# A change to a kernel

A Trainium2 kernel in Tile for eight cores. Each change is traced through the code before it is run; then its result is given, and at the end why.

## The reference

~~~python
import numpy as np
import jax
import jax.numpy as jnp
def _softmax(x, axis=-1):
    return jax.nn.softmax(x, axis=axis)
def _gelu(x):
    return jax.nn.gelu(x, approximate=True)
def _silu(x):
    return jax.nn.silu(x)
def _sigmoid(x):
    return jax.nn.sigmoid(x)
def _layernorm(x, axis=-1, eps=1e-05):
    m = jnp.mean(x, axis=axis, keepdims=True)
    v = jnp.var(x, axis=axis, keepdims=True)
    return (x - m) / jnp.sqrt(v + eps)
def _scatter_add(tgt, idx, src, axis=0):
    return tgt.at[idx].add(src)
def _segment_sum(src, seg, n):
    return jax.ops.segment_sum(src, seg, n)
kernel_name = 'mk_seq_postln_d1_jaxref_r4_e8eba2'
def setup_float32(seed: int=0):
    np.random.seed(seed)
    _w = jnp.asarray
    def _L0_attn_setup():
        import jax, jax.numpy as jnp
        import numpy as np
        B, N, D, BS = (2, 1024, 512, 64)
        def rms_norm(x):
            eps = jnp.asarray(jnp.finfo(x.dtype).eps, x.dtype)
            return x * jax.lax.rsqrt(jnp.mean(x * x, axis=-1, keepdims=True) + eps)
        def la_kernel(q, k, v, bs):
            b, n, d = q.shape
            T = n // bs
            qc = q.reshape(b, T, bs, d).transpose(1, 0, 2, 3)
            kc = k.reshape(b, T, bs, d).transpose(1, 0, 2, 3)
            vc = v.reshape(b, T, bs, d).transpose(1, 0, 2, 3)
            mask = jnp.tril(jnp.ones((bs, bs), q.dtype))
            def step(kv, qkv):
                qt, kt, vt = qkv
                s = jnp.einsum('bid,bjd->bij', qt, kt) * mask
                ot = jnp.einsum('bij,bjd->bid', s, vt) + jnp.einsum('bid,bde->bie', qt, kv)
                kv = kv + jnp.einsum('bjd,bje->bde', kt, vt)
                return (kv, ot)
            kv0 = jnp.zeros((b, d, d), q.dtype)
            _, o = jax.lax.scan(step, kv0, (qc, kc, vc))
            return o.transpose(1, 0, 2, 3).reshape(b, n, d)
        key = jax.random.key(0)
        ks = jax.random.split(key, 6)
        scale = 0.02
        x = jax.random.normal(ks[0], (B, N, D), jnp.float32)
        Wq = jax.random.normal(ks[1], (D, D), jnp.float32) * scale
        Wk = jax.random.normal(ks[2], (D, D), jnp.float32) * scale
        Wv = jax.random.normal(ks[3], (D, D), jnp.float32) * scale
        Wg = jax.random.normal(ks[4], (D, D), jnp.float32) * scale
        Wp = jax.random.normal(ks[5], (D, D), jnp.float32) * scale
        return {'x': x, 'Wq': Wq, 'Wk': Wk, 'Wv': Wv, 'Wg': Wg, 'Wp': Wp}
    _L0_attn_in = _L0_attn_setup()
    def _L0_ffn_setup():
        import jax, jax.numpy as jnp
        import numpy as np
        D_MODEL = 512
        D_EXPERT = 2048
        EPS = 1e-08
        def ternary_quant(w):
            scale = jnp.mean(jnp.abs(w)) + EPS
            q = jnp.clip(jnp.round(w / scale), -1.0, 1.0) * scale
            return w + jax.lax.stop_gradient(q - w)
        key = jax.random.key(0)
        k_x, k_up, k_gate, k_down = jax.random.split(key, 4)
        std_in = 1.0 / np.sqrt(D_MODEL)
        std_exp = 1.0 / np.sqrt(D_EXPERT)
        return {'x': jax.random.normal(k_x, (4, 512, D_MODEL), dtype=jnp.float32), 'W_up': jax.random.normal(k_up, (D_EXPERT, D_MODEL), dtype=jnp.float32) * std_in, 'W_gate': jax.random.normal(k_gate, (D_EXPERT, D_MODEL), dtype=jnp.float32) * std_in, 'W_down': jax.random.normal(k_down, (D_MODEL, D_EXPERT), dtype=jnp.float32) * std_exp}
    _L0_ffn_in = _L0_ffn_setup()
    _d = {'L0_attn_x': _L0_attn_in['x'], 'L0_attn_Wq': _L0_attn_in['Wq'], 'L0_attn_Wk': _L0_attn_in['Wk'], 'L0_attn_Wv': _L0_attn_in['Wv'], 'L0_attn_Wg': _L0_attn_in['Wg'], 'L0_attn_Wp': _L0_attn_in['Wp'], 'L0_ffn_W_up': _L0_ffn_in['W_up'], 'L0_ffn_W_gate': _L0_ffn_in['W_gate'], 'L0_ffn_W_down': _L0_ffn_in['W_down']}
    _x0 = _d['L0_attn_x']
    _d['L0_attn_x'] = jax.random.normal(jax.random.fold_in(jax.random.key(0), 1), (1, 4096, 512), dtype=_x0.dtype)
    del _x0
    return _d
def reference_float32(L0_attn_x, L0_attn_Wq, L0_attn_Wk, L0_attn_Wv, L0_attn_Wg, L0_attn_Wp, L0_ffn_W_up, L0_ffn_W_gate, L0_ffn_W_down):
    def _L0_attn_ref(x, Wq, Wk, Wv, Wg, Wp):
        import jax, jax.numpy as jnp
        import numpy as np
        B, N, D, BS = (2, 1024, 512, 64)
        def rms_norm(x):
            eps = jnp.asarray(jnp.finfo(x.dtype).eps, x.dtype)
            return x * jax.lax.rsqrt(jnp.mean(x * x, axis=-1, keepdims=True) + eps)
        def la_kernel(q, k, v, bs):
            b, n, d = q.shape
            T = n // bs
            qc = q.reshape(b, T, bs, d).transpose(1, 0, 2, 3)
            kc = k.reshape(b, T, bs, d).transpose(1, 0, 2, 3)
            vc = v.reshape(b, T, bs, d).transpose(1, 0, 2, 3)
            mask = jnp.tril(jnp.ones((bs, bs), q.dtype))
            def step(kv, qkv):
                qt, kt, vt = qkv
                s = jnp.einsum('bid,bjd->bij', qt, kt) * mask
                ot = jnp.einsum('bij,bjd->bid', s, vt) + jnp.einsum('bid,bde->bie', qt, kv)
                kv = kv + jnp.einsum('bjd,bje->bde', kt, vt)
                return (kv, ot)
            kv0 = jnp.zeros((b, d, d), q.dtype)
            _, o = jax.lax.scan(step, kv0, (qc, kc, vc))
            return o.transpose(1, 0, 2, 3).reshape(b, n, d)
        xn = rms_norm(x)
        q = jax.nn.silu(jnp.einsum('bnd,od->bno', xn, Wq))
        k = jax.nn.silu(jnp.einsum('bnd,od->bno', xn, Wk))
        v = jax.nn.silu(jnp.einsum('bnd,od->bno', xn, Wv))
        g = jax.nn.sigmoid(jnp.einsum('bnd,od->bno', xn, Wg))
        o = la_kernel(q, k, v, BS) * g
        return jnp.einsum('bnd,od->bno', o, Wp)
    def _L0_ffn_ref(x, W_up, W_gate, W_down):
        import jax, jax.numpy as jnp
        import numpy as np
        D_MODEL = 512
        D_EXPERT = 2048
        EPS = 1e-08
        def ternary_quant(w):
            scale = jnp.mean(jnp.abs(w)) + EPS
            q = jnp.clip(jnp.round(w / scale), -1.0, 1.0) * scale
            return w + jax.lax.stop_gradient(q - w)
        wu = ternary_quant(W_up)
        wg = ternary_quant(W_gate)
        wd = ternary_quant(W_down)
        up = jnp.einsum('bsd,ed->bse', x, wu)
        gate = jnp.einsum('bsd,ed->bse', x, wg)
        hidden = jax.nn.silu(up) * gate
        return jnp.einsum('bse,de->bsd', hidden, wd)
    x = L0_attn_x
    x = _layernorm(x + _L0_attn_ref(x, L0_attn_Wq, L0_attn_Wk, L0_attn_Wv, L0_attn_Wg, L0_attn_Wp), axis=-1)
    x = _layernorm(x + _L0_ffn_ref(x, L0_ffn_W_up, L0_ffn_W_gate, L0_ffn_W_down), axis=-1)
    return x
_drawn_inputs = setup_float32
def setup_float32(seed=0):
    import zlib
    import numpy as np
    out = dict(_drawn_inputs(seed))
    spreads = {}
    factors = {}
    for name, (base, spread) in spreads.items():
        noise = np.random.default_rng([zlib.crc32(name.encode()), seed]).standard_normal(out[name].shape)
        drawn = base * np.exp(spread * noise) if base else spread * noise
        out[name] = jnp.asarray(drawn.astype(out[name].dtype))
    for name, factor in factors.items():
        out[name] = (out[name] * factor).astype(out[name].dtype)
    return out
def setup_inputs():
    return {k: jnp.asarray(v).astype(jnp.bfloat16) for k, v in setup_float32(0).items()}
def reference(**inputs):
    out = reference_float32(**{k: v.astype(jnp.float32) for k, v in inputs.items()})
    return jax.tree.map(lambda v: v.astype(jnp.bfloat16), out)
~~~

## The kernel

This version passes the check below.

~~~python
from contextlib import ExitStack
import concourse.bass as bass
import concourse.tile as tile
from concourse import mybir
from concourse.bass_isa import ReduceOp as RED
from concourse.libnrt import PhysicalAddress, get_dma_mask_from_physical, logical_to_physical_core_id
AF = mybir.ActivationFunctionType
ALU = mybir.AluOpType
AX = mybir.AxisListType
ET = mybir.EngineType
F32 = mybir.dt.float32
BF16 = mybir.dt.bfloat16
I32 = mybir.dt.int32
MESH = ("core_a", "core_b", "hbm")
GROUPS = [list(range(8))]
RMS_EPS = 1.1920928955078125e-07
LN_EPS = 1e-5
Q_EPS = 1e-8
MAGIC = float(0x5F3759DF)
def input_shard_spec():
    return {
        "L0_attn_x": (None, MESH, None),
        "L0_attn_Wg": (("core_a", "core_b"), "hbm"),
        "L0_attn_Wp": (("core_a", "core_b"), "hbm"),
        "L0_ffn_W_up": (MESH, None),
        "L0_ffn_W_gate": (MESH, None),
        "L0_ffn_W_down": (None, MESH),
    }
def kernel(tc, ins, outs):
    nc = tc.nc
    x_d = ins["L0_attn_x"]
    out_d = outs[0]
    P = 128
    H = 256
    with (
        tc.sbuf_pool(name="sb", bufs=1) as sb,
        tc.sbuf_pool(name="wk", bufs=2) as wk,
        tc.psum_pool(name="ptp", bufs=2) as ptp,
        tc.psum_pool(name="pmm", bufs=6) as pmm,
        tc.manual_schedule(engines={ET.PE, ET.Activation, ET.DVE, ET.SP, ET.Pool}),
        ExitStack() as stack,
    ):
        def S(shape, dt, name, tag=None):
            return sb.tile(shape, dt, name=name, tag=tag or name)
        def mm_tile():
            return pmm.tile([P, 512], F32, name="mm")
        def tp_tile():
            return ptp.tile([P, 1024], BF16, name="tp")
        xT = S([P, 4, 512], BF16, "xT")
        wT = {n: S([P, 4, 512], BF16, f"w{n}T") for n in "kvq"}
        gp_nat = S([P, 2, 256], BF16, "gp_nat")
        g_loc = S([P, 264], BF16, "g_loc")
        p_loc = S([P, 256], BF16, "p_loc")
        ugT = S([P, 2, 4, 256], BF16, "ugT")
        dT = S([P, 2, 512], BF16, "dT")
        x_sb = S([P, 4, 512], BF16, "x_sb")
        xv = x_d[0].rearrange("(t p) d -> p t d", p=P)
        nc.sync.dma_start(out=x_sb[:, 0:2, :], in_=xv[:, 0:2, :])
        for c in (0, H):
            nc.sync.dma_start_transpose(out=wT["k"][:, :, c : c + H], in_=ins["L0_attn_Wk"][c : c + H, :])
        nc.sync.dma_start_transpose(out=xT[:, :, H:512], in_=x_d[0][H:512, :])
        nc.sync.dma_start_transpose(out=wT["v"][:, :, 0:H], in_=ins["L0_attn_Wv"][0:H, :])
        nc.sync.dma_start(out=x_sb[:, 2:4, :], in_=xv[:, 2:4, :])
        nc.sync.dma_start_transpose(out=wT["v"][:, :, H:512], in_=ins["L0_attn_Wv"][H:512, :])
        nc.sync.dma_start_transpose(out=wT["q"][:], in_=ins["L0_attn_Wq"][:, :])
        nc.sync.dma_start_transpose(out=ugT[:, 0], in_=ins["L0_ffn_W_up"][:, :])
        nc.sync.dma_start_transpose(out=ugT[:, 1], in_=ins["L0_ffn_W_gate"][:, :])
        nc.sync.dma_start_transpose(out=dT[:], in_=ins["L0_ffn_W_down"][:, :])
        warm = S([P, 512], BF16, "warm")
        nc.vector.memset(warm[:], 0.0)
        tiny = S([P, 1], F32, "tiny")
        nc.vector.memset(tiny[:], 1.0)
        tiny2 = S([P, 1], F32, "tiny2")
        nc.vector.memset(tiny2[:], 1.0)
        eps = S([P, 1], F32, "eps")
        nc.vector.memset(eps[:], LN_EPS)
        eps4 = S([P, 1], F32, "eps4")
        nc.vector.memset(eps4[:], 4.0 * LN_EPS)
        nc.scalar.activation(out=tiny[:], in_=tiny[:], func=AF.Silu)
        ident = S([P, P], BF16, "ident")
        nc.gpsimd.memset(ident[:], 1.0)
        nc.gpsimd.affine_select(out=ident[:], in_=ident[:], compare_op=ALU.is_equal, fill=0.0, base=0, pattern=[[1, P]], channel_multiplier=-1)
        ones = S([P, P], BF16, "ones")
        nc.vector.memset(ones[:], 1.0)
        cmask = S([P, 3 * P], BF16, "cmask")
        g_all = S([P, 8, 264], BF16, "g_all")
        p_all = S([P, 8, 2, P], BF16, "p_all")
        ug_loc = [S([P, 1024], BF16, f"ug_loc{i}") for i in range(2)]
        ug_all = [S([P, 8, 1024], BF16, f"ug_all{i}") for i in range(2)]
        dn_loc = S([P, 1024], BF16, "dn_loc")
        dn_all = S([P, 8, 1024], BF16, "dn_all")
        kv_loc = S([P, 2048], BF16, "kv_loc")
        kv_rcv = S([P, 2048], BF16, "kv_rcv")
        pf_loc = S([P, 2048], BF16, "pf_loc")
        pf_rcv = S([P, 2048], BF16, "pf_rcv")
        o_loc = [S([P, 512], BF16, f"o_loc{t}") for t in range(4)]
        o_rcv = [S([P, 7, 512], BF16, f"o_rcv{t}") for t in range(4)]
        nc.gpsimd.memset(cmask[:], 1.0)
        for b in (0, 2):
            nc.gpsimd.affine_select(out=cmask[:, b * P : (b + 1) * P], in_=cmask[:, b * P : (b + 1) * P], compare_op=ALU.is_ge, fill=0.0, base=0, pattern=[[1, P]], channel_multiplier=-1)
        nc.gpsimd.memset(pf_loc[:, 0:H], 0.0)
        def ln_mv(parts, mv=None):
            if mv is None:
                mv = wk.tile([P, 2], F32, name="mv")[:]
            st = wk.tile([P, len(parts), 6], F32, name="st", tag=f"st{len(parts)}")
            for j, z in enumerate(parts):
                nc.vector.bn_stats(out=st[:, j, :], in_=z)
            nc.vector.bn_aggr(out=mv, in_=st[:].rearrange("p a b -> p (a b)"))
            return mv
        def ln_rstd(mv, e):
            y = wk.tile([P, 1], F32, name="y")
            nc.scalar.activation(out=y[:], in_=mv[:, 1:2], func=AF.Abs_reciprocal_sqrt, bias=e[:])
            return y[:]
        def ln_nmr(mv, y):
            nb = wk.tile([P, 1], F32, name="nb")
            nc.vector.scalar_tensor_tensor(out=nb[:], in0=mv[:, 0:1], scalar=-1.0, in1=y, op0=ALU.mult, op1=ALU.mult)
            return nb
        def ln_dve(out, z, mv, y):
            nc.vector.tensor_scalar(out=out, in0=z, scalar1=mv[:, 0:1], scalar2=y, op0=ALU.subtract, op1=ALU.mult)
        def ln_act(out, z, nb, y):
            nc.scalar.activation(out=out, in_=z, func=AF.Identity, scale=y, bias=nb[:])
        def rsqrt2(y, var, e, t):
            w = wk.tile([P, 2], F32, name="rs_t")
            nc.vector.tensor_scalar(out=t, in0=var, scalar1=e, scalar2=None, op0=ALU.add)
            nc.vector.tensor_scalar(out=y.bitcast(I32), in0=t.bitcast(I32), scalar1=-0.5, scalar2=MAGIC, op0=ALU.mult, op1=ALU.add)
            for _ in range(2):
                nc.vector.tensor_tensor(out=w[:], in0=y, in1=y, op=ALU.mult)
                nc.vector.scalar_tensor_tensor(out=w[:], in0=w[:], scalar=-0.5, in1=t, op0=ALU.mult, op1=ALU.mult)
                nc.vector.scalar_tensor_tensor(out=y, in0=w[:], scalar=1.5, in1=y, op0=ALU.add, op1=ALU.mult)
        def tr4(dst_tile, srcs):
            for i, s in enumerate(srcs):
                nc.tensor.transpose(dst_tile[:, i * P : (i + 1) * P], s, ident[:])
        def evac(eng, out, in_):
            if eng == "a":
                nc.scalar.copy(out=out, in_=in_)
            else:
                nc.vector.tensor_copy(out=out, in_=in_)
        wps = mm_tile()
        def warm_up(n):
            for _ in range(n):
                nc.tensor.matmul(wps[:], lhsT=warm[:, 0:P], rhs=warm[:], start=True, stop=True)
        warm_up(5)
        ss = S([P, 4], F32, "ss")
        msq = S([P, 4], F32, "msq")
        rx = S([P, 4], F32, "rx")
        k_sb = S([P, 4, 512], BF16, "k_sb")
        v_sb = S([P, 4, 512], BF16, "v_sb")
        def x_sq(t):
            junk = wk.tile([P, 512], BF16, name="junk")
            nc.scalar.activation(out=junk[:], in_=x_sb[:, t, :], func=AF.Square, scale=512.0**-0.5, accum_out=ss[:, t : t + 1])
        def x_bn(t):
            st = wk.tile([P, 6], F32, name="st_x")
            mv = wk.tile([P, 2], F32, name="mv_x")
            nc.vector.bn_stats(out=st[:], in_=x_sb[:, t, :])
            nc.vector.bn_aggr(out=mv[:], in_=st[:])
            nc.vector.scalar_tensor_tensor(out=ss[:, t : t + 1], in0=mv[:, 0:1], scalar=mv[:, 0:1], in1=mv[:, 1:2], op0=ALU.mult, op1=ALU.add)
        def x_r(h):
            c = slice(2 * h, 2 * h + 2)
            rsqrt2(rx[:, c], ss[:, c], RMS_EPS, msq[:, c])
        dg = S([P, 512], BF16, "dg")
        rb = S([P, 512], BF16, "rb")
        xnT = S([P, 4, 512], BF16, "xnT")
        def x_rb(h):
            c = slice(h * H, (h + 1) * H)
            for t in (2 * h, 2 * h + 1):
                nc.vector.tensor_scalar(out=dg[:, t * P : (t + 1) * P], in0=ident[:], scalar1=rx[:, t : t + 1], scalar2=None, op0=ALU.mult)
            nc.gpsimd.partition_all_reduce(rb[:, c], dg[:, c], P, RED.add)
        def x_mul(h):
            c = slice(h * H, (h + 1) * H)
            for kd in range(4):
                nc.vector.tensor_tensor(out=xnT[:, kd, c], in0=xT[:, kd, c], in1=rb[:, c], op=ALU.mult)
        def silu(dst, t, ps):
            nc.scalar.activation(out=dst[:, t, :], in_=ps[:], func=AF.Silu, scale=rx[:, t : t + 1])
        def x_tr(t, n):
            for k in range(0, 4, n):
                tp = mm_tile()[:].bitcast(BF16) if t else tp_tile()
                for i in range(n):
                    nc.tensor.transpose(tp[:, i * P : (i + 1) * P], x_sb[:, t, (k + i) * P : (k + i + 1) * P], ident[:])
                nc.vector.tensor_copy(out=xT[:, k : k + n, t * P : (t + 1) * P], in_=tp[:, 0 : n * P].rearrange("p (k n) -> p k n", k=n))
        x_sq(0)
        x_sq(1)
        x_tr(0, 2)
        x_tr(1, 4)
        kp = [mm_tile() for _ in range(4)]
        def proj(nm, ps, t, lo, hi):
            for kd in range(4):
                nc.tensor.matmul(ps[:, lo:hi], lhsT=xT[:, kd, t * P : (t + 1) * P], rhs=wT[nm][:, kd, lo:hi], start=kd == 0, stop=kd == 3)
        for c in (0, H):
            for t in (0, 1):
                proj("k", kp[t], t, c, c + H)
        x_r(0)
        x_rb(0)
        for t in (2, 3):
            proj("k", kp[t], t, 0, 512)
        for t in (0, 1):
            silu(k_sb, t, kp[t])
        for i, n in enumerate("gp"):
            nc.scalar.dma_start(out=gp_nat[:, i, :], in_=ins[f"L0_attn_W{n}"][:, :])
        x_sq(2)
        x_bn(3)
        x_mul(0)
        x_r(1)
        x_rb(1)
        x_mul(1)
        vp = [mm_tile() for _ in range(4)]
        for t, c in ((0, 0), (1, 0), (2, 0), (0, H), (1, H), (3, 0), (2, H), (3, H)):
            proj("v", vp[t], t, c, c + H)
        for t in (0, 1):
            silu(v_sb, t, vp[t])
        for t in (2, 3):
            silu(k_sb, t, kp[t])
        for t in (2, 3):
            silu(v_sb, t, vp[t])
        kT = S([P, 4, 4, P], BF16, "kT", tag="wkT")
        nc.sync.dma_start_transpose(out=kT[:].rearrange("p t k n -> p (t k) n"), in_=k_sb[:].rearrange("p t d -> p (t d)"))
        gtp = tp_tile()
        tr4(gtp, [gp_nat[:, i, k * P : (k + 1) * P] for i in range(2) for k in range(2)])
        kva = S([P, 2048], BF16, "kva")
        def kv_half(h):
            for kd in range(4):
                ps = mm_tile()
                for t in (2 * h, 2 * h + 1):
                    nc.tensor.matmul(ps[:], lhsT=k_sb[:, t, kd * P : (kd + 1) * P], rhs=v_sb[:, t, :], start=t == 2 * h, stop=t == 2 * h + 1)
                sl = slice(kd * 512, (kd + 1) * 512)
                if h == 0:
                    nc.scalar.copy(out=kva[:, sl], in_=ps[:])
                else:
                    nc.vector.tensor_tensor(out=kv_loc[:, sl], in0=ps[:], in1=kva[:, sl], op=ALU.add)
        asum = S([P, 3], F32, "asum")
        junk_w = S([P, 2, 1024], BF16, "junk_w", tag="pf2")
        def abs_sum(i, w, on_act):
            out = asum[:, i : i + 1]
            w = w.rearrange("p a b -> p (a b)")
            if on_act:
                nc.scalar.activation(out=junk_w[:, i - 1], in_=w, func=AF.Abs, accum_out=out)
            else:
                nc.vector.tensor_reduce(out=out, in_=w, axis=AX.X, op=ALU.add, apply_absolute_value=True)
        nc.vector.memset(g_loc[:, 262:264], 0.0)
        nc.vector.tensor_copy(out=g_loc[:, 0:256], in_=gtp[:, 0:256])
        nc.vector.tensor_copy(out=p_loc[:], in_=gtp[:, 256:512])
        cc = stack.enter_context(tc.collective(
            replica_groups=GROUPS,
            shared_outs=[g_all[:], p_all[:], ug_all[0][:], ug_all[1][:], dn_all[:], kv_rcv[:], pf_rcv[:], *[o[:] for o in o_rcv]],
            sems=10,
        ))
        sem = list(cc.sems)
        def bcast(dst, src, s, **kw):
            inc = cc.remote_dma_broadcast_einops(dst, src, remote_sem=sem[s], **kw)
            cc.wait_inc(sem[s], inc, acquire=[dst])
        kv_half(0)
        kv_half(1)
        abs_sum(0, ugT[:, 0], False)
        abs_sum(1, ugT[:, 1], True)
        abs_sum(2, dT[:], True)
        bcast(kv_rcv[:], kv_loc[:], 1, rearrange="R p (S f) -> S p (R f)", sizes={"S": 8})
        nc.vector.tensor_copy(out=g_loc[:, 256:259], in_=asum[:])
        nc.vector.tensor_tensor(out=g_loc[:, 259:262], in0=asum[:], in1=g_loc[:, 256:259], op=ALU.subtract)
        bcast(g_all[:], g_loc[:], 0, repeat="R p f -> S p R f")
        p_inc = cc.remote_dma_broadcast_einops(p_all[:].rearrange("p r k o -> p r (k o)"), p_loc[:], remote_sem=sem[2], repeat="R p f -> S p R f")
        nc.gpsimd.tensor_scalar(out=tiny2[:], in0=tiny2[:], scalar1=1.0, scalar2=None, op0=ALU.mult)
        def tern(eng, dst, src, i):
            pos = wk.tile([P, 4, P], BF16, name="pos", tag=f"pos{eng is nc.gpsimd}")
            neg = wk.tile([P, 4, P], BF16, name="neg", tag=f"neg{eng is nc.gpsimd}")
            eng.tensor_scalar(out=pos[:], in0=src, scalar1=thr[:, i : i + 1], scalar2=None, op0=ALU.is_gt)
            eng.tensor_scalar(out=neg[:], in0=src, scalar1=nthr[:, i : i + 1], scalar2=None, op0=ALU.is_lt)
            eng.tensor_tensor(out=dst, in0=pos[:], in1=neg[:], op=ALU.subtract)
        qT = S([P, 4, 512], BF16, "qT")
        tg = S([P, 4, 512], BF16, "tg")
        def proj_t(i, ot):
            ps = mm_tile()
            for kd in range(4):
                w = wT["q"][:, kd, ot * P : (ot + 1) * P] if i == 0 else g_all[:, 2 * ot + kd // 2, (kd % 2) * P : (kd % 2 + 1) * P]
                nc.tensor.matmul(ps[:], lhsT=w, rhs=xnT[:, kd, :], start=kd == 0, stop=kd == 3)
            if i == 0:
                nc.scalar.activation(out=qT[:, ot, :], in_=ps[:], func=AF.Silu)
            else:
                nc.scalar.activation(out=tg[:, ot, :], in_=ps[:], func=AF.Tanh, scale=0.5)
        for ot in range(4):
            proj_t(0, ot)
        sps = [mm_tile(), mm_tile()]
        for kds in ((0, 1, 2), (3,)):
            for h in range(2):
                b = h * H
                for kd in kds:
                    nc.tensor.matmul(sps[h][:, 0:H], lhsT=kT[:, 2 * h, kd, :], rhs=qT[:, kd, b : b + H], start=kd == 0, stop=False)
                    nc.tensor.matmul(sps[h][:, H : H + P], lhsT=kT[:, 2 * h + 1, kd, :], rhs=qT[:, kd, b + P : b + H], start=False, stop=kd == 3)
        sh1 = S([P, 8, H], BF16, "sh1", tag="og0")
        sh2 = S([P, 8, H], BF16, "sh2", tag="wvT")
        kr = kv_rcv[:].rearrange("p (r f) -> p r f", r=8)
        pl = pf_loc[:].rearrange("p (r f) -> p r f", r=8)
        nc.vector.tensor_copy(out=sh1[:, 0], in_=kr[:, 0])
        nc.vector.tensor_tensor(out=sh1[:, 1:7], in0=kr[:, 1:7], in1=kr[:, 0:6], op=ALU.add)
        nc.vector.tensor_copy(out=pl[:, 1:3], in_=sh1[:, 0:2])
        nc.vector.tensor_tensor(out=sh2[:, 2:7], in0=sh1[:, 2:7], in1=sh1[:, 0:5], op=ALU.add)
        nc.vector.tensor_copy(out=pl[:, 3:5], in_=sh2[:, 2:4])
        nc.vector.tensor_tensor(out=pl[:, 5:6], in0=sh2[:, 4:5], in1=kr[:, 0:1], op=ALU.add)
        nc.vector.tensor_tensor(out=pl[:, 6:7], in0=sh2[:, 5:6], in1=sh1[:, 1:2], op=ALU.add)
        nc.vector.tensor_tensor(out=pl[:, 7:8], in0=sh2[:, 6:7], in1=sh2[:, 2:3], op=ALU.add)
        pf_inc = cc.remote_dma_broadcast_einops(pf_rcv[:], pf_loc[:], remote_sem=sem[2], rearrange="R p (S f) -> S p (R f)", sizes={"S": 8})
        cc.wait_inc(sem[2], p_inc + pf_inc, acquire=[pf_rcv[:], p_all[:]])
        sT = []
        for h in range(2):
            s = S([P, 3 * P], BF16, f"sT{h}")
            nc.vector.tensor_tensor(out=s[:], in0=sps[h][:, 0 : 3 * P], in1=cmask[:], op=ALU.mult)
            sT.append(s)
        for ot in range(3):
            proj_t(1, ot)
        sbp = mm_tile()
        nc.tensor.matmul(sbp[:, 0:48], lhsT=ones[:], rhs=g_all[:, :, 256:262], start=True, stop=True)
        ssw = S([P, 3], F32, "ssw")
        nc.vector.tensor_reduce(out=ssw[:], in_=sbp[:, 0:48].rearrange("p (r h c) -> p c r h", r=8, c=3), axis=AX.XY, op=ALU.add)
        scl = S([P, 3], F32, "scl")
        thr = S([P, 3], F32, "thr")
        nthr = S([P, 3], F32, "nthr")
        sgd = S([P, 1], F32, "sgd")
        nc.vector.tensor_scalar(out=scl[:], in0=ssw[:], scalar1=1.0 / 1048576.0, scalar2=Q_EPS, op0=ALU.mult, op1=ALU.add)
        nc.vector.tensor_scalar(out=thr[:], in0=scl[:], scalar1=0.5, scalar2=None, op0=ALU.mult)
        nc.vector.tensor_scalar(out=nthr[:], in0=scl[:], scalar1=-0.5, scalar2=None, op0=ALU.mult)
        nc.vector.tensor_tensor(out=sgd[:], in0=scl[:, 1:2], in1=scl[:, 2:3], op=ALU.mult)
        def ug_tern(eng, et):
            for i in range(2):
                tern(eng, ug_loc[et][:, i * 512 : (i + 1) * 512].rearrange("p (k e) -> p k e", k=4), ugT[:, i, :, et * P : (et + 1) * P], i)
            bcast(ug_all[et][:], ug_loc[et][:], 3 + et, repeat="R p f -> S p R f")
        ug_tern(nc.vector, 0)
        ug_tern(nc.gpsimd, 1)
        proj_t(1, 3)
        nc.scalar.activation(out=tiny[:], in_=tiny[:], func=AF.Abs_reciprocal_sqrt)
        og = S([P, 4, 512], BF16, "og", tag="kv_loc")
        pf2 = S([P, 2048], BF16, "pf2")
        po = {}
        def pv(h, *prs, e2s=(0, 1)):
            for pr in prs:
                if e2s[0] == 0:
                    po[h, pr] = mm_tile()
                ps = po[h, pr]
                for e2 in e2s:
                    et = 2 * pr + e2
                    c = e2 * H
                    nc.tensor.matmul(ps[:, c : c + H], lhsT=v_sb[:, 2 * h, et * P : (et + 1) * P], rhs=sT[h][:, 0:H], start=e2 == 0, stop=False)
                    nc.tensor.matmul(ps[:, c + P : c + H], lhsT=v_sb[:, 2 * h + 1, et * P : (et + 1) * P], rhs=sT[h][:, H : H + P], start=False, stop=False)
        def inter(h, pr):
            st = (pf_rcv, pf2)[h]
            ps = po[h, pr]
            for e2 in range(2):
                et = 2 * pr + e2
                c = e2 * H
                for kd in range(4):
                    nc.tensor.matmul(ps[:, c : c + H], lhsT=st[:, kd * 512 + et * P : kd * 512 + (et + 1) * P], rhs=qT[:, kd, h * H : (h + 1) * H], start=False, stop=e2 == 1 and kd == 3)
        def gate(h, pr):
            nc.vector.scalar_tensor_tensor(
                out=og[:, 2 * pr : 2 * pr + 2, h * H : (h + 1) * H],
                in0=tg[:, 2 * pr : 2 * pr + 2, h * H : (h + 1) * H],
                scalar=1.0,
                in1=po[h, pr][:].rearrange("p (e n) -> p e n", e=2),
                op0=ALU.add,
                op1=ALU.mult,
            )
        x1 = S([P, 4, 512], BF16, "x1")
        x1T = S([P, 4, 512], BF16, "x1T")
        zp = [None] * 4
        def out_proj(t, *ets):
            if 0 in ets:
                zp[t] = mm_tile()
            for et in ets:
                nc.tensor.matmul(zp[t][:], lhsT=og[:, et, t * P : (t + 1) * P], rhs=p_all[:, et // 2 :: 2, et % 2, :], start=et == 0, stop=et == 3)
        def resid(t, z=None):
            if z is None:
                z = wk.tile([P, 512], F32, name="z")[:]
            nc.vector.scalar_tensor_tensor(out=z, in0=x_sb[:, t, :], scalar=2.0, in1=zp[t][:], op0=ALU.mult, op1=ALU.add)
            return z
        def x1_tr(t, eng):
            tp = tp_tile()
            tr4(tp, [x1[:, t, kd * P : (kd + 1) * P] for kd in range(4)])
            evac(eng, x1T[:, :, t * P : (t + 1) * P], tp[:, 0:512].rearrange("p (k n) -> p k n", k=4))
        pv(0, 0, 1)
        for pr in range(2):
            inter(0, pr)
            gate(0, pr)
            c = slice(0, 512) if pr == 0 else slice(512, 2048)
            nc.vector.tensor_tensor(out=pf2[:, c], in0=pf_rcv[:, c], in1=kva[:, c], op=ALU.add)
        pv(1, 0)
        pv(1, 1, e2s=(0,))
        out_proj(0, 0, 1, 2, 3)
        out_proj(1, 0, 1, 2, 3)
        z0 = resid(0)
        mv0 = ln_mv([z0])
        y0 = ln_rstd(mv0, eps4)
        z1 = resid(1)
        nb0 = ln_nmr(mv0, y0)
        ln_act(x1[:, 0, :], z0, nb0, y0)
        pv(1, 1, e2s=(1,))
        inter(1, 0)
        gate(1, 0)
        mv1 = ln_mv([z1])
        y1 = ln_rstd(mv1, eps4)
        inter(1, 1)
        gate(1, 1)
        nb1 = ln_nmr(mv1, y1)
        ln_act(x1[:, 1, :], z1, nb1, y1)
        x1_tr(0, "d")
        out_proj(2, 0, 1)
        out_proj(3, 0, 1)
        out_proj(2, 2, 3)
        out_proj(3, 2, 3)
        x1_tr(1, "a")
        z23 = S([P, 2, 512], F32, "z23", tag="k_sb")
        mv23 = wk.tile([P, 2, 2], F32, name="mv23")
        y23 = wk.tile([P, 2], F32, name="y23")
        for i in range(2):
            resid(2 + i, z23[:, i])
        for i in range(2):
            ln_mv([z23[:, i]], mv23[:, i])
        nc.scalar.activation(out=y23[:], in_=mv23[:, :, 1], func=AF.Abs_reciprocal_sqrt, bias=eps4[:])
        nc.scalar.activation(out=tiny[:], in_=tiny[:], func=AF.Silu)
        for i in range(2):
            ln_dve(x1[:, 2 + i, :], z23[:, i], mv23[:, i], y23[:, i : i + 1])
        hT = [S([P, 4, 512], BF16, f"hT{i}", tag=n) for i, n in enumerate(("wkT", "wvT", "xT", "xnT"))]
        def ug_tiles(n):
            pu = mm_tile()
            if n <= H:
                return pu[:, 0:n], pu[:, n : 2 * n]
            return pu[:, 0:n], mm_tile()[:, 0:n]
        def ug_mm(pp, j, lo, hi, off=0):
            R, et = j % 8, j // 8
            for i, ps in enumerate(pp):
                for kd in range(4):
                    w = (i * 4 + kd) * P
                    nc.tensor.matmul(ps[:, off : off + hi - lo], lhsT=ug_all[et][:, R, w : w + P], rhs=x1T[:, kd, lo:hi], start=kd == 0, stop=kd == 3)
        def ug_act(pp, j, lo, hi):
            n = hi - lo
            gu, pg = pp
            su = wk.tile([P, 512], BF16, name="su")
            nc.scalar.activation(out=su[:, 0:n], in_=gu, func=AF.Silu, scale=scl[:, 0:1])
            nc.vector.scalar_tensor_tensor(out=hT[j // 4][:, j % 4, lo:hi], in0=pg, scalar=sgd[:], in1=su[:, 0:n], op0=ALU.mult, op1=ALU.mult)
        def up_gate(j, lo, hi):
            pp = ug_tiles(hi - lo)
            ug_mm(pp, j, lo, hi)
            ug_act(pp, j, lo, hi)
        NA = 8
        def a_blk(i, k, g):
            return hT[2 * (1 - k) + g][:, :, i * P : (i + 1) * P]
        def b_blk(k, n):
            c = (1 - k) * 512 + n * H
            return dn_all[:, :, c : c + H]
        A_SUM = [(7, (0, 1), (1, 1), ALU.subtract), (5, (0, 0), (0, 1), ALU.add), (1, (0, 0), (1, 1), ALU.add), (2, (1, 0), (1, 1), ALU.add), (6, (1, 0), (0, 0), ALU.subtract)]
        B_SUM = [(3, (0, 1), (1, 1), ALU.subtract), (4, (1, 0), (0, 0), ALU.subtract), (1, (0, 0), (1, 1), ALU.add), (7, (1, 0), (1, 1), ALU.add), (6, (0, 0), (0, 1), ALU.add)]
        sap = [S([P, 2, 8, P], BF16, f"sa{i}", tag=n) for i, n in enumerate(("k_sb", "x_sb", "pf_loc"))]
        sa = {r[0]: sap[i // 2][:, i % 2] for i, r in enumerate(A_SUM)}
        sbm = {r[0]: S([P, 8, H], BF16, f"sb{r[0]}", tag=n) for r, n in zip(B_SUM, ("qT", "tg", "v_sb", "kva", "pf2"))}
        def a_sum(i):
            m, p, q, op = A_SUM[i]
            for g in range(2):
                nc.vector.tensor_tensor(out=sa[m][:, 4 * g : 4 * g + 4], in0=a_blk(*p, g), in1=a_blk(*q, g), op=op)
        def b_sum(i):
            m, p, q, op = B_SUM[i]
            nc.vector.tensor_tensor(out=sbm[m][:], in0=b_blk(*p), in1=b_blk(*q), op=op)
        def st_a(m, k):
            if m in (3, 4):
                return a_blk(0 if m == 3 else 1, 0 if m == 3 else 1, k // 4)[:, k % 4, :]
            return sa[m][:, k]
        def st_b(m, k):
            if m in (2, 5):
                return b_blk(0 if m == 2 else 1, 0 if m == 2 else 1)[:, k, :]
            return sbm[m][:, k, :]
        pp = [ug_tiles(H), ug_tiles(H)]
        for c in (0, P):
            for j in (0, 1):
                ug_mm(pp[j], j, c, c + P, c)
        for j in (0, 1):
            ug_act(pp[j], j, 0, H)
        for j in range(2, NA - 1):
            up_gate(j, 0, H)
        x1_tr(2, "d")
        x1_tr(3, "a")
        up_gate(NA - 1, 0, H)
        for et in range(2):
            tern(nc.vector, dn_loc[:, et * 512 : (et + 1) * 512].rearrange("p (k e) -> p k e", k=4), dT[:, et].rearrange("p (k e) -> p k e", k=4), 2)
        bcast(dn_all[:], dn_loc[:], 5, repeat="R p f -> S p R f")
        for j in range(NA, 16):
            up_gate(j, 0, 512)
            if 10 <= j < 15:
                b_sum(j - 10)
        for j in range(NA):
            up_gate(j, H, 512)
            if j < 5:
                a_sum(j)
        def down(ps, t, lo, hi, first):
            for n, j in enumerate(range(16)):
                R, et = j % 8, j // 8
                nc.tensor.matmul(ps, lhsT=hT[j // 4][:, j % 4, t * P : (t + 1) * P], rhs=dn_all[:, R, et * 512 + lo : et * 512 + hi], start=first and n == 0, stop=n == 15)
        nc.scalar.activation(out=tiny[:], in_=tiny[:], func=AF.Abs_reciprocal_sqrt)
        def strassen(m):
            ps = mm_tile()
            for k in range(8):
                nc.tensor.matmul(ps[:, 0:H], lhsT=st_a(m, k), rhs=st_b(m, k), start=k == 0, stop=k == 7)
            return ps[:, 0:H]
        ov = out_d[0].rearrange("(r t p) d -> t p r d", r=8, p=P)
        def send(t):
            s = sem[6 + t]
            for arm in tc.SwitchCoreId([ET.Pool, ET.SP], n=512):
                rank = arm.logical % 8
                phys = [logical_to_physical_core_id(arm.logical - rank + r, node_id_4=arm.node_id_4, trn_type="TRN2") for r in range(8)]
                masks = [get_dma_mask_from_physical(phys[r], phys[0]) for r in range(8)]
                if rank == 0:
                    nc.sync.dma_start(out=ov[t][:, 0, :], in_=o_loc[t][:])
                    cc.wait_inc(s, sum(m.bit_count() for m in masks[1:]), acquire=[o_rcv[t][:]])
                    nc.sync.dma_start(out=ov[t][:, 1:8, :], in_=o_rcv[t][:])
                else:
                    to = PhysicalAddress.from_phys(phys[0], node_id=arm.node_id_4)
                    cc.remote_dma(o_rcv[t][:, rank - 1, :], o_loc[t][:], remote_sem=s, pid=to.pnc, routing_id=to.rid, dma_engine_mask=masks[rank])
        za = wk.tile([P, 512], F32, name="z")
        zb = wk.tile([P, 512], F32, name="z")
        za1, za2, zb1, zb2 = za[:, 0:H], za[:, H:512], zb[:, 0:H], zb[:, H:512]
        def acc(out, a, b, op=ALU.add):
            nc.vector.tensor_tensor(out=out, in0=a, in1=b, op=op)
        def finish(t, z):
            mv = ln_mv([z])
            y = ln_rstd(mv, eps)
            ln_dve(o_loc[t][:], z, mv, y)
            send(t)
        m = strassen(3)
        acc(za2, x1[:, 0, H:512], m)
        acc(zb2, x1[:, 1, H:512], m)
        m = strassen(4)
        acc(za1, x1[:, 0, 0:H], m)
        acc(zb1, x1[:, 1, 0:H], m)
        m = strassen(5)
        acc(za1, za1, m, ALU.subtract)
        acc(za2, za2, m)
        m = strassen(1)
        acc(za1, za1, m)
        acc(zb2, zb2, m)
        m = strassen(7)
        acc(za1, za1, m)
        finish(0, za[:])
        m = strassen(2)
        acc(zb1, zb1, m)
        acc(zb2, zb2, m, ALU.subtract)
        m = strassen(6)
        acc(zb2, zb2, m)
        finish(1, zb[:])
        ps = mm_tile()
        down(ps[:], 2, 0, 512, True)
        z = wk.tile([P, 512], F32, name="z")
        acc(z[:], ps[:], x1[:, 2, :])
        finish(2, z[:])
        C = 384
        zc = wk.tile([P, C], F32, name="zc")
        ps = mm_tile()
        down(ps[:, 0:C], 3, 0, C, True)
        acc(zc[:], ps[:, 0:C], x1[:, 3, 0:C])
        ps = mm_tile()
        nc.tensor.matmul(ps[:, 0 : 512 - C], lhsT=ident[:], rhs=x1[:, 3, C:512], start=True, stop=False)
        down(ps[:, 0 : 512 - C], 3, C, 512, False)
        mv = ln_mv([zc[:], ps[:, 0 : 512 - C]])
        zd = wk.tile([P, 512 - C], F32, name="zd")
        nc.vector.tensor_scalar(out=zd[:], in0=ps[:, 0 : 512 - C], scalar1=mv[:, 0:1], scalar2=None, op0=ALU.subtract)
        y = ln_rstd(mv, eps)
        nc.scalar.activation(out=o_loc[3][:, C:512], in_=zd[:], func=AF.Copy, scale=y)
        ln_dve(o_loc[3][:, 0:C], zc[:], mv, y)
        send(3)
~~~

## The check

Each version is built for the chip and then run in the instruction-level simulator with its race detector on. The run must end, and the outputs must be finite and agree with the reference within bounds. A version can fail by a data race, a semaphore race, a deadlock, NaN or inf, wrong values, a read of memory that it has not written, or a refusal by the build. The simulator fills memory that was never written with NaN and refuses most reads of bytes that still belong to an earlier tile. Tile gives a tile its slot at its first write; tiles of one tag take their slots in the order in which the code first writes them, while other ready work may be reordered; a deadlock over slots is found when the kernel is built. The race detector takes semaphore waits and drains, with what follows from them, as order. Queue order serves between TensorE's matmuls and transposes, except in the row-tile case below; on another engine it does not order a compute instruction's write after an earlier compute instruction's read, whatever the distance. It also counts as data races, when nothing orders them, two engines on one PSUM bank and 32-partition quadrant, reads included; two matmuls from different row tiles of one tiling mode into one bank and quadrant; and two Pool instructions in which different Q7 cores both read or both write the same 16 partitions, the cores being counted from each operand's start partition. A wait on an engine's compute instruction covers its earlier compute instructions. Most reads of SBUF or PSUM bytes last written under another tensor's name are refused, padding included.

## Change 1, to the kernel above

~~~diff
--- before.py
+++ after.py
@@ -323,6 +323,9 @@
             bcast(ug_all[et][:], ug_loc[et][:], 3 + et, repeat="R p f -> S p R f")
         ug_tern(nc.vector, 0)
         ug_tern(nc.gpsimd, 1)
+        for et in range(2):
+            tern(nc.gpsimd, dn_loc[:, et * 512 : (et + 1) * 512].rearrange("p (k e) -> p k e", k=4), dT[:, et].rearrange("p (k e) -> p k e", k=4), 2)
+        bcast(dn_all[:], dn_loc[:], 5, repeat="R p f -> S p R f")
         proj_t(1, 3)
         nc.scalar.activation(out=tiny[:], in_=tiny[:], func=AF.Abs_reciprocal_sqrt)
         og = S([P, 4, 512], BF16, "og", tag="kv_loc")
@@ -437,6 +440,75 @@
             ug_mm(pp, j, lo, hi)
             ug_act(pp, j, lo, hi)
         NA = 8
+        def acc(out, a, b, op=ALU.add):
+            nc.vector.tensor_tensor(out=out, in0=a, in1=b, op=op)
+        PAIRS = ((9, 10), (12, 13))
+        wsum = [S([P, 4, 2, 2, P], BF16, f"ws{i}", tag=n) for i, n in enumerate(("x_sb", "wqT"))]
+        xsum = S([P, 4, 2, H], BF16, "xsum", tag="qT")
+        def w_blk(pi, r, k):
+            j = PAIRS[pi][r]
+            return ug_all[j // 8][:, j % 8, :].rearrange("p (i k e) -> p i k e", i=2, k=4)[:, :, 2 * k : 2 * k + 2, :]
+        def x_blk(k, h):
+            return x1T[:, 2 * k : 2 * k + 2, h * H : (h + 1) * H]
+        def w_sums(eng, pi):
+            s = [wsum[pi][:, n] for n in range(4)]
+            eng.tensor_tensor(out=s[0], in0=w_blk(pi, 1, 0), in1=w_blk(pi, 1, 1), op=ALU.add)
+            eng.tensor_tensor(out=s[1], in0=s[0], in1=w_blk(pi, 0, 0), op=ALU.subtract)
+            eng.tensor_tensor(out=s[2], in0=w_blk(pi, 0, 0), in1=w_blk(pi, 1, 0), op=ALU.subtract)
+            eng.tensor_tensor(out=s[3], in0=w_blk(pi, 0, 1), in1=s[1], op=ALU.subtract)
+        def x_sums():
+            t = [xsum[:, n] for n in range(4)]
+            acc(t[0], x_blk(0, 1), x_blk(0, 0), ALU.subtract)
+            acc(t[1], x_blk(1, 1), t[0], ALU.subtract)
+            acc(t[2], x_blk(1, 1), x_blk(0, 1), ALU.subtract)
+            acc(t[3], t[1], x_blk(1, 0), ALU.subtract)
+        def pair(pi, j):
+            def prod(m):
+                ps = mm_tile()
+                a = {1: w_blk(pi, 0, 0), 2: w_blk(pi, 0, 1), 3: wsum[pi][:, 3], 4: w_blk(pi, 1, 1), 5: wsum[pi][:, 0], 6: wsum[pi][:, 1], 7: wsum[pi][:, 2]}[m]
+                b = {1: x_blk(0, 0), 2: x_blk(1, 0), 3: x_blk(1, 1), 4: xsum[:, 3], 5: xsum[:, 0], 6: xsum[:, 1], 7: xsum[:, 2]}[m]
+                for i in range(2):
+                    for k in range(2):
+                        nc.tensor.matmul(ps[:, i * H : (i + 1) * H], lhsT=a[:, i, k, :], rhs=b[:, k, :], start=k == 0, stop=k == 1)
+                return ps[:]
+            def out_a(c):
+                su = wk.tile([P, 512], BF16, name="su")
+                nc.scalar.activation(out=su[:, 0:H], in_=c[:, 0:H], func=AF.Silu, scale=scl[:, 0:1])
+                return su
+            def out_v(r, h, c, su):
+                j = PAIRS[pi][r]
+                nc.vector.scalar_tensor_tensor(out=hT[j // 4][:, j % 4, h * H : (h + 1) * H], in0=c[:, H:512], scalar=sgd[:], in1=su[:, 0:H], op0=ALU.mult, op1=ALU.mult)
+            uu = S([P, 2, 512], F32, f"uu{pi}", tag=("kv_loc", "pf_loc")[pi])
+            cx = S([P, 2, 512], F32, f"cx{pi}", tag=("og0", "k_sb")[pi])
+            u2, u3, c11, c22 = uu[:, 0], uu[:, 1], cx[:, 0], cx[:, 1]
+            s1 = wk.tile([P, 512], F32, name="z")[:]
+            p1 = prod(1)
+            nc.scalar.copy(out=s1, in_=p1)
+            p2 = prod(2)
+            acc(c11, s1, p2)
+            s00 = out_a(c11)
+            p6 = prod(6)
+            acc(u2, s1, p6)
+            p5 = prod(5)
+            out_v(0, 0, c11, s00)
+            c12 = s1
+            acc(c12, u2, p5)
+            pp = ug_tiles(512)
+            ug_mm(pp, j, 0, 512)
+            p7 = prod(7)
+            p4 = prod(4)
+            p3 = prod(3)
+            ug_act(pp, j, 0, 512)
+            acc(u3, u2, p7)
+            acc(c22, u3, p5)
+            s11 = out_a(c22)
+            acc(u3, u3, p4)
+            s10 = out_a(u3)
+            out_v(1, 1, c22, s11)
+            acc(c12, c12, p3)
+            s01 = out_a(c12)
+            out_v(1, 0, u3, s10)
+            out_v(0, 1, c12, s01)
         def a_blk(i, k, g):
             return hT[2 * (1 - k) + g][:, :, i * P : (i + 1) * P]
         def b_blk(k, n):
@@ -444,16 +516,16 @@
             return dn_all[:, :, c : c + H]
         A_SUM = [(7, (0, 1), (1, 1), ALU.subtract), (5, (0, 0), (0, 1), ALU.add), (1, (0, 0), (1, 1), ALU.add), (2, (1, 0), (1, 1), ALU.add), (6, (1, 0), (0, 0), ALU.subtract)]
         B_SUM = [(3, (0, 1), (1, 1), ALU.subtract), (4, (1, 0), (0, 0), ALU.subtract), (1, (0, 0), (1, 1), ALU.add), (7, (1, 0), (1, 1), ALU.add), (6, (0, 0), (0, 1), ALU.add)]
-        sap = [S([P, 2, 8, P], BF16, f"sa{i}", tag=n) for i, n in enumerate(("k_sb", "x_sb", "pf_loc"))]
-        sa = {r[0]: sap[i // 2][:, i % 2] for i, r in enumerate(A_SUM)}
-        sbm = {r[0]: S([P, 8, H], BF16, f"sb{r[0]}", tag=n) for r, n in zip(B_SUM, ("qT", "tg", "v_sb", "kva", "pf2"))}
+        sa = {}
+        sbm = {}
         def a_sum(i):
             m, p, q, op = A_SUM[i]
             for g in range(2):
                 nc.vector.tensor_tensor(out=sa[m][:, 4 * g : 4 * g + 4], in0=a_blk(*p, g), in1=a_blk(*q, g), op=op)
-        def b_sum(i):
+        def b_sum(eng, i):
             m, p, q, op = B_SUM[i]
-            nc.vector.tensor_tensor(out=sbm[m][:], in0=b_blk(*p), in1=b_blk(*q), op=op)
+            sbm[m] = S([P, 8, H], BF16, f"sb{m}", tag=("tg", "v_sb", "kva", "pf2", "qT")[i])
+            eng.tensor_tensor(out=sbm[m][:], in0=b_blk(*p), in1=b_blk(*q), op=op)
         def st_a(m, k):
             if m in (3, 4):
                 return a_blk(0 if m == 3 else 1, 0 if m == 3 else 1, k // 4)[:, k % 4, :]
@@ -473,13 +545,17 @@
         x1_tr(2, "d")
         x1_tr(3, "a")
         up_gate(NA - 1, 0, H)
-        for et in range(2):
-            tern(nc.vector, dn_loc[:, et * 512 : (et + 1) * 512].rearrange("p (k e) -> p k e", k=4), dT[:, et].rearrange("p (k e) -> p k e", k=4), 2)
-        bcast(dn_all[:], dn_loc[:], 5, repeat="R p f -> S p R f")
-        for j in range(NA, 16):
-            up_gate(j, 0, 512)
-            if 10 <= j < 15:
-                b_sum(j - 10)
+        for pi in range(2):
+            w_sums(nc.gpsimd, pi)
+        x_sums()
+        up_gate(8, 0, 512)
+        pair(0, 11)
+        pair(1, 14)
+        up_gate(15, 0, 512)
+        for i in range(5):
+            b_sum(nc.gpsimd, i)
+        sap = [S([P, 2, 8, P], BF16, f"sa{i}", tag=n) for i, n in enumerate(("k_sb", "x_sb", "pf_loc"))]
+        sa.update({r[0]: sap[i // 2][:, i % 2] for i, r in enumerate(A_SUM)})
         for j in range(NA):
             up_gate(j, H, 512)
             if j < 5:
@@ -511,8 +587,6 @@
         za = wk.tile([P, 512], F32, name="z")
         zb = wk.tile([P, 512], F32, name="z")
         za1, za2, zb1, zb2 = za[:, 0:H], za[:, H:512], zb[:, 0:H], zb[:, H:512]
-        def acc(out, a, b, op=ALU.add):
-            nc.vector.tensor_tensor(out=out, in0=a, in1=b, op=op)
         def finish(t, z):
             mv = ln_mv([z])
             y = ln_rstd(mv, eps)
~~~

### Trace

1. Hunks in order.
 - (a) The `dn_loc` ternarisation and the `sem[5]` broadcast move up after `ug_tern(nc.gpsimd, 1)`, and the engine becomes Pool.
 - (b) `acc` moves up. New tiles are `wsum` (tags `x_sb`, `wqT`), `xsum` (tag `qT`), `uu` (tags `kv_loc`, `pf_loc`), `cx` (tags `og0`, `k_sb`) and `s1` (wk `z`). `pair` makes seven products for blocks (9,10) and (12,13).
 - (c) `sa` and `sbm` become lazy, `b_sum` takes an engine, and its tags are reordered.
 - (d) The loop over j = 8..15 becomes 8, pair(0, 11), pair(1, 14), 15; then `b_sum` runs on Pool and `sap` is allocated.
 - (e) The old `acc` is removed.

2. Hunk (a). Does the earlier `tern` read something unready? `thr`/`nthr` column 2 are written by DVE before `ug_tern`, and `dT` arrived early because `abs_sum(2, dT[:], True)` reads it. Pool's pos/neg tags keep shape [P,4,P] with 2 bufs. The removed block's `bcast` takes its `wait_inc(sem[5], inc, acquire=[dst])` with it. `sem[5]` still has one broadcast and one wait, and every core runs the same order 3, 4, 5. All operands are in SBUF, so GpSimd's lack of PSUM access is respected. How `wait_inc` picks its engine is not printed.

3. Space and tags. `wsum` is 4·2·2·128·2 = 4096 B, and `x_sb` and `wqT` are 4·512·2 = 4096 B. `xsum` is 4·2·256·2 = 4096 B, equal to `qT`. `uu` and `cx` are 2·512·4 = 4096 B, equal to their tags. No tag is new, so no growth.
 - Order by tag: `x_sb`: x_sb, ws0, sa1. `k_sb`: k_sb, z23, cx1, sa0. `pf_loc`: pf_loc, uu1, sa2. `kv_loc`: kv_loc, og, uu0. `qT`: qT, xsum, sb6.
 - Does a late reader of an old tile follow the new tile? `x_sb` is last read in `resid(3)`, `wqT` in `proj_t(0, 3)`, `qT` in `inter(1, 1)`, and `og` in `out_proj(3, 2, 3)`. All precede. `sap` comes after both pairs, so `sa0` follows `cx1`. sb6 on Pool needs `xsum` released by pair(1)'s matmuls, which do not depend on that Pool instruction.

4. Pool sums. `w_blk` is [P,2,2,128] with i step 512, and k and e merge to a run of 256. Out is contiguous. Data comes from `ug_all`, acquired by sems 3 and 4. For pi=0, j=9 gives `ug_all[1][:, 1]` and j=10 gives `[:, 2]`; pi=1 gives slots 4 and 5. Operands start at partition 0, so each Q7 core keeps its own partitions. Values are ternary, so the sums are small integers, exact in bf16.

5. PSUM slots, `mm` with 6 bufs. In pair 0 the order is p1, p2, p6, p5, pu, pg (six live), then p7, p4, p3. p7 needs p1's slot, freed by `nc.scalar.copy(out=s1, in_=p1)`. p4 needs p2's, freed by `acc(c11, s1, p2)`. p3 needs p6's, freed by `acc(u2, s1, p6)`. These come ahead in the ACT and DVE queues of anything that wants p7, p4 or p3. Pair 1's p1 needs one free slot, and pu's is free once `ug_act` has read it; that needs none of p7, p4 or p3. So no cycle. In `prod`, two column groups share a bank, and the second `start=k == 0` clears bits only after the first group has finished, harmless by the zero-region rule the Trainium skill gives on its PSUM page.

6. wk tags. `su` has 2 slots: s00, ug_act's, s11, s10, s01. s01 needs s11 released by `out_v(1, 1, c22, s11)`, which is earlier in DVE order. `z` has 2 slots: z0, z1, s1, s1', za, zb, z, which is consistent. `acc(c12, u2, p5)` overwrites `s1` after its readers `c11` and `u2`; the tracker orders a tile's write after its reads. Each `acc` has at most one PSUM input.

7. Coverage: j = 8; 9, 10 and 11; 12, 13 and 14; 15. All sixteen blocks get all tokens, since `out_v` writes (0,0), (1,1), (1,0), (0,1) per pair. No hT byte is left unwritten.

8. Algebra of `pair`. Write Ark = `w_blk(pi, r, k)` and Bkh = `x_blk(k, h)`, in 1-based form.
 - Sums: s0 = A21+A22, s1 = A21+A22−A11, s2 = A11−A21, s3 = A12−s1.
 - t0 = B12−B11, t1 = B22−B12+B11, t2 = B22−B12, t3 = t1−B21, from `acc(t[3], t[1], x_blk(1, 0), ALU.subtract)`.
 - Products: P1 = A11B11, P2 = A12B21, P3 = s3·B22, P4 = A22·t3, P5 = s0·t0, P6 = s1·t1, P7 = s2·t2.
 - C11 = P1+P2, correct. u2 = P1+P6. C12 = u2+P5+P3 and C22 = u2+P7+P5 match Winograd's form.

9. What should C21 be? u3 = P1+P6+P7. P6+P7 = A22(B22−B12) + (A21+A22−A11)B11. Adding A11B11 gives u3 = A21B11 + A22·t1. The wanted value is A21B11 + A22B21 = u3 − A22(t1−B21) = u3 − P4.

10. The code says `acc(u3, u3, p4)`, and `def acc(out, a, b, op=ALU.add)` makes it an addition. Could t3 carry the other sign? The kernel's own use `acc(za1, za1, m, ALU.subtract)` and the t0 line both take in0 − in1, so t3 = t1 − B21. The a and b dictionaries for m=4 give `w_blk(pi, 1, 1)` and `xsum[:, 3]`, with no negation. Thus C21 becomes A21B11 + A22(2·t1 − B21).

11. Size. With unit-variance inputs, the right C21 has variance about 0.5+0.5 = 1 in units of the projection; the wrong one has 0.5 + 0.5·(4·3+1) = 7. It enters both halves of `prod`, up and gate, so silu(up)·gate for j = 10 and 13, tokens 0..255 of each core, is several times too large and mostly unrelated to the truth. That is 2 of 16 hidden blocks, feeding output tiles 0 and 1 through `strassen`. The down projection then carries an error comparable with or above the true FFN term, and the layernorm does not hide it. Values stay finite.

12. Remaining places. `b_sum` on Pool reads `dn_all`, acquired by sem 5, and its five tags are dead by then; `sbm` is filled before `strassen` reads it. `sa.update` precedes `a_sum(0)`, and the `enumerate` of names keeps the mapping by index. These places hold.

13. Weighing. No race, deadlock, space or unwritten-read fault follows from the printed lines. The sign of P4 is certain on every schedule and makes a quarter of each pair's outputs wrong, so the forecast is a run that ends with finite but wrong values.

Verdict before the run: it gives wrong values (chance of passing: 3 in 100).

### Result

The version gave wrong values.

~~~text
AssertionError: relative error 8.362886e-02 > 2e-2
assert 0.08362885946535996 < 0.02
~~~

## Trying a fix

Steps 9 and 10 found this fault: `acc(u3, u3, p4)` adds P4, although `xsum[:, 3]` holds t1 − B21, so C21 needs u3 − P4. The message's relative error 8.362886e-02 against the bound 2e-2 fits one wrong quarter in each of `pair(0, 11)` and `pair(1, 14)`. The other six products and their signs need no change.

~~~diff
--- before.py
+++ after.py
@@ -503,5 +503,5 @@
             acc(c22, u3, p5)
             s11 = out_a(c22)
-            acc(u3, u3, p4)
+            acc(u3, u3, p4, ALU.subtract)
             s10 = out_a(u3)
             out_v(1, 1, c22, s11)
~~~

With the subtraction, u3 − P4 is A21B11 + A22B21, the wanted C21, and the other three quarters already match. Operands, tiles, slots and instruction order stay as they were, so the run that ended before should end again. What remains is rounding: `xsum` holds differences in bf16, and block (1, 0) carries three such terms. Those errors touch four of sixteen blocks and should stay well below 2e-2. Chance of passing: 95 in 100.

The patched version passed the check.

The run confirms the cause and the forecast: the sign of P4 was the only fault that this check sees. The patch cures it, adds no order and gives up nothing of the change; the other accumulations in `pair` carry the signs their sums need. The run does not show how far the error lies below the bound, it tested no hunk alone, and the patched version was not run on a chip.

## Why change 1 failed

The rule is the identity A21B11 + A22B21 = u3 − P4. It comes from the operand sums of `x_sums` and `w_sums`, together with the default in `def acc(out, a, b, op=ALU.add)`, which adds unless told otherwise. Before the change, `up_gate` computed these blocks with plain matmuls summed over `kd` in PSUM, with no sign to choose. A chip would compute the same wrong sum: this is arithmetic, not timing.

The trace in hindsight. Steps 8 to 10 decided it: they expanded the products and showed that P4 has to be subtracted where `acc` adds. Recounted, these hold: the new tiles `wsum`, `xsum`, `uu` and `cx` are 4096 B each, and six `mm` tiles are live through pu and pg. The sum 0.5 + 0.5·(4·3 + 1) = 7 in step 11 is right as arithmetic, but it takes B11, B12 and B22 as uncorrelated. Unit variance does not give that, and the attention adds to each token sums over the earlier ones, so the factor 7 and "mostly unrelated to the truth" are not established; the wrong sign does not depend on them. Step 11's "comparable with or above the true FFN term" is an estimate that the message neither confirms nor refutes; it shows only that the bound was exceeded. Step 2 left the engine of `wait_inc` open; by default it executes nothing and holds no engine, and later accesses of the buffers in `acquire=` wait for the count. The passing run of the patched version supports what the trace concluded on slots, tags and coverage, in the simulator only.

To carry over. When a change replaces plain matmuls by a Strassen or Winograd scheme, expand every output block from the printed operand sums and check the sign of each accumulation, including calls that leave the operator at its default.
